# Mean of gathered embedding rows per user, projected with a bias

A Trainium2 kernel in raw Bass, and a series of changes to it. Each change is traced through the code, then its result is given.

For each of eight tiles of 128 users, DVE sorts the ids, and the Pool queue gathers 26 table rows per user into a ring of twelve `rows` slots, plus up to 14 more through compacted `rest_rows` gathers; for a tile whose extras do not fit there, a branch takes all of them instead. PE sums tile 0's columns and some of tiles 1 and 2 in the PSUM tensor `turned` through diagonal masks, and DVE sums the others in `sums`. The mean is transposed and split into `mean_hi` and `mean_lo`, and each 500-column load of the weights into `w_hi` and `w_lo`. A unit pairs one load with one tile and takes three products in one of six `acc` banks, which ACT or DVE copies to `stage` for SP to store. PE, ACT, DVE and SP run the same unit list `units`, Pool runs the columns, and explicit semaphores order the buffers between engines.

## The inputs

The reference program's inputs, by name, type and shape:

~~~text
r_sequence_ids: int32 [1024, 200]
L0_rec_emb_table: float32 [12500, 512]
L0_rec_proj_w: float32 [512, 12500]
L0_rec_proj_b: float32 [12500]
~~~

## The kernel

This version passes the check below.

~~~python
import concourse.bass as bass
from concourse import mybir
from contextlib import ExitStack
def mean_embedding_projection(nc, ids, table, proj, bias, out, FAST=26,
                              JOIN=(0, 10, 14, 17, 20, 22, 24, 26)):
    F32, F32R, BF16 = mybir.dt.float32, mybir.dt.float32r, mybir.dt.bfloat16
    I32, U32 = mybir.dt.int32, mybir.dt.uint32
    ALU, ACT, AX = mybir.AluOpType, mybir.ActivationFunctionType, mybir.AxisListType
    P = 128
    USERS, SEQ = ids.shape
    ITEMS, HID = table.shape
    TILES = USERS // P
    K = HID // P
    TOP = 8
    BW = 500
    NB = ITEMS // BW
    BACK = 1
    TURNS = TOP // BACK
    ROUNDS = 5
    SORTED = ROUNDS * TOP
    REST = SORTED - FAST
    REST_AT = 14
    LISTED = -(-FAST // TOP) * TOP
    RAW, SPLIT, BIAS, ROWS, PLACED, BANKS = 2, 5, 4, 12, 2, 6
    CH = 2
    ON_PE, DIAGS = ((0, FAST), (18, FAST), (24, FAST)), 4
    RAW_MORE, MORE_LOADS = 2, 16
    ACT_TILES, BOTH_TILES = 1, 5
    PART_AT = (0, 32, 64)
    BIAS_ROWS = PART_AT[-1] + NB
    COLS = FAST * TILES
    GROUP, STAGE = 1, 11
    AGAIN = LISTED - FAST
    MORE = -(-(SEQ - FAST) // TOP)
    KEY_OPS = 4
    SORT_OPS = KEY_OPS + 2 * ROUNDS
    SORT_NEXT, SELECT_NEXT = (1, 5, 9, 13, 17), 19
    TURN_AHEAD, MEAN_AHEAD, REST_AHEAD, SUM_AHEAD = 1, 3, 3, 3
    RAW_AT = TILES * (SEQ + -(-(SEQ - FAST) // TOP))
    VALUES, PLACE, TOTALS, BEFORE = P, P + REST, 2 * P, 2 * P + 2 * TILES
    assert NB * BW == ITEMS and FAST % CH == 0 and ROWS % CH == 0 and STAGE * GROUP * BW >= TILES * SEQ
    assert len(SORT_NEXT) == ROUNDS and PLACE < TOTALS
    assert NB <= PART_AT[1] and BIAS_ROWS <= P
    start = [max(0, q - (SPLIT - 1)) if t else 0 for t, q in enumerate(JOIN)]
    LOADS = start[-1] + NB
    steps = []
    for q in range(LOADS):
        for t in range(1, TILES):
            if JOIN[t] == q:
                steps += [(x, t, 1) for x in range(start[t], q)]
        here = [t for t in range(TILES) if JOIN[t] <= q < start[t] + NB]
        steps.append((q, here[0], len(here)))
    units = [(q, first + m) for q, first, n in steps for m in range(n)]
    UNITS = len(units)
    assert UNITS == TILES * NB
    first_unit = [min(r for r, (x, _) in enumerate(units) if x == q) for q in range(LOADS)]
    last_unit = [max(r for r, (x, _) in enumerate(units) if x == q) for q in range(LOADS)]
    joined = [min(r for r, (_, x) in enumerate(units) if x == t) for t in range(TILES)]
    stores, at = [], 0
    for q, first, n in steps:
        for m in range(0, n, GROUP):
            stores.append((at + m, q, first + m, min(GROUP, n - m)))
        at += n
    by_act = [r < joined[ACT_TILES] or r < joined[BOTH_TILES] and r % 2 == 0 for r in range(UNITS)]
    nth_moved = [sum(by_act[x] == by_act[r] for x in range(r)) for r in range(UNITS)]
    late = sorted({units[r][0] for r in range(UNITS) if not by_act[r]})
    late_first = [min(r for r, (x, _) in enumerate(units) if x == q and not by_act[r]) for q in late]
    late_last = [max(r for r, (x, _) in enumerate(units) if x == q and not by_act[r]) for q in late]
    pe_columns = [range(*ON_PE[t]) if t < len(ON_PE) else range(0) for t in range(TILES)]
    by_pe = [j in pe_columns[t] for t in range(TILES) for j in range(FAST)]
    nth = [sum(by_pe[x] == by_pe[c] for x in range(c)) for c in range(COLS)]
    dve_last = [max((c for c in range(FAST * t, FAST * (t + 1)) if not by_pe[c]), default=None) for t in range(TILES)]
    assert all(at % CH == 0 for pair in ON_PE for at in pair)
    GATHER_LEAD, PAUSE_AT = 5, 4
    def column_due(c):
        t, j = divmod(c, FAST)
        if by_pe[c]:
            return joined[t] - 2 - (FAST - 1 - j) // 3
        begin, end = joined[t - 1] - 2 if t > 1 else 0, joined[t] - SUM_AHEAD
        return begin + (end - begin) * j // (dve_last[t] - FAST * t)
    ONCE = RAW + RAW_MORE
    raw_slot = [q if q <= ONCE else (q - 1) % ONCE if q < MORE_LOADS else q % RAW for q in range(LOADS)]
    raw_turn = [sum(raw_slot[x] == raw_slot[q] for x in range(q + 1)) for q in range(LOADS)]
    raw_last = [max((x for x in range(q) if raw_slot[x] == raw_slot[q]), default=None) for q in range(LOADS)]
    assert MORE_LOADS < JOIN[TILES // 2] and RAW_AT + BW <= (STAGE - K) * BW
    split_due = [None] * SPLIT + [min(last_unit[q - SPLIT] + 1, first_unit[q] - 1) for q in range(SPLIT, LOADS)]
    w_view = proj.rearrange("(k p) n -> p k n", p=P)
    out_view = out.rearrange("(m p) n -> p m n", p=P)
    ids_view = ids.rearrange("(m p) s -> p m s", p=P)
    bias_view = bias.rearrange("(b n) -> b n", n=BW)
    ctx = ExitStack()
    with ctx:
        def sb(name, shape, dt):
            return ctx.enter_context(nc.sbuf_tensor(name, shape, dt))
        def sem(name):
            return ctx.enter_context(nc.semaphore(name))
        ids_sb = sb("ids_sb", [P, TILES, SEQ], I32)
        shift = sb("shift", [P, SEQ], F32)
        key = sb("key", [P, SEQ], F32)
        top = sb("top", [P, TILES, SORTED], F32)
        index = sb("index", [P, TILES, SORTED], U32)
        count = sb("count", [P, TILES], F32)
        count1 = sb("count1", [P, TILES], F32)
        inv_count = sb("inv_count", [P, TILES], F32)
        limit = sb("limit", [P, MORE], I32)
        ones = sb("ones", [P, 1], F32)
        zero = sb("zero", [P, 1], F32)
        hit = sb("hit", [1, TILES, MORE], F32)
        rounds_f = sb("rounds_f", [1, 2 * TILES], F32)
        need = sb("need", [1, 2 * TILES], I32)
        many = sb("many", [P, 2 * TILES], BF16)
        fits = sb("fits", [P, TILES], F32)
        misses = sb("misses", [P, TILES], F32)
        rest = sb("rest", [P, TILES], BF16)
        before = sb("before", [P, TILES], F32)
        through = sb("through", [P, TILES], F32)
        ones_b = sb("ones_b", [P, P], BF16)
        earlier = sb("earlier", [P, P], BF16)
        slot_col = sb("slot_col", [P, 1], I32)
        slots = sb("slots", [P, P], F32)
        own_slot = sb("own_slot", [P, 1], F32)
        select = sb("select", [P, P], F32)
        mask = sb("mask", [P, TILES, FAST], F32)
        diag = sb("diag", [P, DIAGS, P], F32)
        bias_parts = sb("bias_parts", [BIAS_ROWS, BW], BF16)
        pick = sb("pick", [BIAS_ROWS, NB], BF16)
        placed = sb("placed", [P, PLACED, P], F32)
        rank = sb("rank", [P, 1], F32)
        chosen = sb("chosen", [P, REST], F32)
        value = sb("value", [P, 1], F32)
        rest_index = sb("rest_index", [P, TILES], U32)
        rest_rows = sb("rest_rows", [P, HID], F32)
        rest_mean = sb("rest_mean", [P, HID], F32)
        rows = sb("rows", [P, ROWS, HID], F32)
        mean = sb("mean", [P, HID], F32)
        ident = sb("ident", [P, P], F32)
        with ExitStack() as over_means:
            raw_more = []
            for part in ("hi", "lo"):
                over_means.enter_context(nc.sbuf_tensor(f"before_raw_{part}", [P, TILES // 2, K * P], F32))
                raw_more.append(over_means.enter_context(nc.sbuf_tensor(f"raw_at_{part}", [P, K, BW], F32)))
                over_means.enter_context(nc.sbuf_tensor(f"behind_raw_{part}", [P, TILES // 2 * K * P - K * BW], F32))
        mean_hi = sb("mean_hi", [P, TILES, K * P], F32R)
        mean_lo = sb("mean_lo", [P, TILES, K * P], F32R)
        fb_key = sb("fb_key", [P, SEQ + AGAIN], F32)
        fb_top = sb("fb_top", [P, TOP], F32)
        fb_index = sb("fb_index", [P, TOP], U32)
        fb_rows = sb("fb_rows", [P, BACK, HID], F32)
        w_raw = sb("w_raw", [P, RAW, K, BW], F32)
        with ExitStack() as over_halves:
            last_halves = []
            for part in ("hi", "lo"):
                over_halves.enter_context(nc.sbuf_tensor(f"before_diags_{part}", [P, SPLIT - 1, K, BW], F32))
                last_halves.append(over_halves.enter_context(nc.sbuf_tensor(f"diags_at_{part}", [P, K * BW], F32)))
        w_hi = sb("w_hi", [P, SPLIT, K, BW], F32R)
        w_lo = sb("w_lo", [P, SPLIT, K, BW], F32R)
        bias_sb = sb("bias_sb", [P, BIAS, BW], F32)
        stage = sb("stage", [P, STAGE, GROUP, BW], F32)
        slot_row = diag[:, 0].bitcast(I32)
        first_diags = [half[:, P * i:P * (i + 1)] for half in last_halves for i in range(K * BW // P)]
        start_area = stage[:].rearrange("p g m n -> p (g m n)")
        valid = start_area[:, 0:TILES * SEQ].rearrange("p (t s) -> p t s", t=TILES)
        over = start_area[:, TILES * SEQ:TILES * (SEQ + MORE)].rearrange("p (t r) -> p t r", t=TILES)
        raw_once = start_area[:, (STAGE - K) * BW:].rearrange("p (k n) -> p k n", k=K)
        bias_raw = start_area[0:BIAS_ROWS, RAW_AT:RAW_AT + BW]
        acc = ctx.enter_context(nc.psum_tensor("acc", [P, BANKS, 512], F32))
        turned = ctx.enter_context(nc.psum_tensor("turned", [P, K * P], F32))
        sums = ctx.enter_context(nc.psum_tensor("sums", [P, HID], F32))
        overs = sums[0:1]
        first_list = acc[:, BANKS - 1]
        s_ids0 = sem("first_ids_loaded")
        s_ids = sem("ids_loaded")
        s_const = sem("constants_set")
        s_ident = sem("identity_built")
        s_sort = sem("sort_steps")
        s_index = sem("index_ready")
        s_totals = sem("totals_summed")
        s_before = sem("places_summed")
        s_select = sem("select_steps")
        s_listed = sem("rests_listed")
        s_placed = sem("places_ready")
        s_slot = sem("slot_steps")
        s_rest_index = sem("rest_index_ready")
        s_rest_zeroed = sem("rest_rows_zeroed")
        s_rest_rows = sem("rest_rows_gathered")
        s_rest = sem("rests_summed")
        s_rest_mean = sem("rest_means_ready")
        s_count = sem("count_steps")
        s_overs = sem("overs_summed")
        s_need = sem("needs_ready")
        s_zeroed = sem("rows_zeroed")
        s_rows = [sem(f"rows_gathered{i}") for i in range(ROWS)]
        s_added = sem("columns_added_by_tensor")
        s_summed = sem("columns_summed")
        s_cleared = sem("sums_cleared")
        s_mean = sem("means_ready")
        s_turned = sem("means_turned")
        s_mean_hi = sem("mean_hi_ready")
        s_mean_lo = sem("mean_lo_ready")
        s_fb = [sem(f"branch_steps{t}") for t in range(TILES)]
        s_fb_go = sem("branch_index_ready")
        s_fb_rows = sem("branch_rows_gathered")
        s_pool_passed = sem("pool_passed")
        s_dve_passed = sem("dve_passed")
        s_raw = [sem(f"w_loaded{i}") for i in range(RAW + RAW_MORE + 1)]
        s_bias = [sem(f"bias_loaded{i}") for i in range(BIAS)]
        s_w_hi = sem("w_hi_ready")
        s_w_lo = sem("w_lo_ready")
        s_product = sem("products_done")
        s_moved_by_act = sem("banks_freed_by_act")
        s_moved_by_dve = sem("banks_freed_by_dve")
        s_masks = sem("masks_ready")
        s_diag = sem("diagonals_ready")
        s_bias_zero = sem("bias_rows_zeroed")
        s_bias_raw = sem("bias_rows_loaded")
        s_bias_hi = sem("bias_high_ready")
        s_bias_parts = sem("bias_split_steps")
        s_pick = sem("pick_steps")
        s_stored = [sem(f"stored{i}") for i in range(STAGE)]
        block = ctx.enter_context(nc.Block())
        def further(engine, t):
            return engine.value_load(need[0:1, t + TILES:t + TILES + 1], min_val=0, max_val=MORE)
        def further_before(engine, t):
            return engine.value_load(need[0:1, t:t + 1], min_val=0, max_val=MORE * TILES)
        def wait_moved(engine, r):
            engine.wait_ge(s_moved_by_act if by_act[r] else s_moved_by_dve, nth_moved[r] + 1)
        def wait_used(engine, c):
            engine.wait_ge(s_added if by_pe[c] else s_summed, nth[c] + 1)
        def raw(q):
            if raw_slot[q] == ONCE:
                return raw_once
            return w_raw[:, raw_slot[q]] if raw_slot[q] < RAW else raw_more[raw_slot[q] - RAW][:]
        def diagonal_of(c):
            return first_diags[c] if c < FAST else diag[:, nth[c] % DIAGS]
        def list_of(t):
            return turned if t else first_list
        @block.sync
        def _(sp):
            def load_w(q):
                if raw_last[q] is not None:
                    sp.wait_ge(s_w_lo, raw_last[q] + 1)
                sp.dma_start(raw(q), w_view[:, :, bass.ts(q % NB, BW)]).then_inc(s_raw[raw_slot[q]], 16)
            def load_bias(i):
                if i >= BIAS:
                    wait_moved(sp, late_last[i - BIAS])
                sp.dma_start(bias_sb[:, i % BIAS], bias_view[late[i] % NB:late[i] % NB + 1].to_broadcast([P, BW])).then_inc(
                    s_bias[i % BIAS], 16)
            def store(g):
                r, q, first, n = stores[g]
                wait_moved(sp, r + n - 1)
                sp.dma_start(out_view[:, first:first + n, bass.ts(q % NB, BW)],
                             stage[:, g % STAGE, 0:n]).then_inc(s_stored[g % STAGE], 16)
            sp.dma_start(ids_sb[:, 0], ids_view[:, 0]).then_inc(s_ids0, 16)
            sp.dma_start(ids_sb[:, 1:], ids_view[:, 1:]).then_inc(s_ids, 16)
            for q in range(RAW):
                load_w(q)
            sp.wait_ge(s_bias_zero, 1)
            for at in PART_AT:
                sp.dma_start(bias_raw[at:at + NB], bias_view).then_inc(s_bias_raw, 16)
            first_loads = [q for q in range(LOADS) if raw_last[q] is None or raw_last[q] < SPLIT]
            for q in first_loads[RAW:]:
                load_w(q)
                if q == ONCE:
                    for i in range(BIAS):
                        load_bias(i)
            sp.wait_ge(s_bias_parts, 3)
            for r in range(UNITS):
                for g in range(len(stores)):
                    if stores[g][0] + stores[g][3] - 1 == r:
                        store(g)
                for q in range(len(first_loads), LOADS):
                    if split_due[raw_last[q]] == r:
                        load_w(q)
                for i in range(BIAS, len(late)):
                    if r == late_last[i - BIAS]:
                        load_bias(i)
            for i in range(STAGE):
                sp.wait_ge(s_stored[i], 16 * len(range(i, len(stores), STAGE)))
        @block.gpsimd
        def _(pool):
            def alone():
                pool.sem_inc(s_pool_passed, 1)
            pool.memset(ident[:], 0.0).then_inc(s_ident, 1)
            pool.wait_ge(s_ident, 1)
            pool.affine_select(out=ident[:], in_=ident[:], compare_op=ALU.not_equal, fill=1.0, base=0,
                               pattern=[[-1, P]], channel_multiplier=1).then_inc(s_ident, 1)
            pool.iota(limit[:], pattern=[[TOP, MORE]], base=FAST, channel_multiplier=0).then_inc(s_ident, 1)
            pool.iota(slot_row, pattern=[[1, P]], base=0, channel_multiplier=0).then_inc(s_ident, 1)
            pool.iota(slot_col[:], pattern=[[1, 1]], base=0, channel_multiplier=1).then_inc(s_ident, 1)
            pool.memset(ones_b[:], 1.0).then_inc(s_ident, 1)
            pool.wait_ge(s_ident, 6)
            pool.affine_select(out=earlier[:], in_=ones_b[:], compare_op=ALU.is_ge, fill=0.0, base=-1,
                               pattern=[[1, P]], channel_multiplier=-1).then_inc(s_ident, 1)
            def gather(dst, column):
                return pool.indirect_dma_start(
                    out=dst, out_offset=None, in_=table,
                    in_offset=bass.IndirectOffsetOnAxis(ap=column, axis=0),
                    bounds_check=ITEMS - 1, oob_is_err=False)
            for t in range(TILES):
                for j in range(FAST):
                    c = FAST * t + j
                    if j == REST_AT:
                        pool.wait_ge(s_rest_index, t + 1)
                        if t:
                            pool.wait_ge(s_rest, t)
                        else:
                            pool.wait_ge(s_rest_zeroed, 1)
                        alone()
                        gather(rest_rows[:], rest_index[:, t:t + 1]).then_inc(s_rest_rows, 16)
                    if j % TOP == 0:
                        pool.wait_ge(s_index, ROUNDS * t + j // TOP + 1)
                    if c % CH == 0:
                        if c < ROWS:
                            pool.wait_ge(s_zeroed, c // CH + 1)
                        else:
                            wait_used(pool, c - ROWS + CH - 1)
                        if c == FAST + PAUSE_AT:
                            pool.wait_ge(s_mean_lo, 1)
                        if t > 1 and column_due(c) > GATHER_LEAD:
                            wait_moved(pool, column_due(c) - GATHER_LEAD - 1)
                        alone()
                    elif j % TOP == 0:
                        alone()
                    gather(rows[:, c % ROWS], index[:, t, j:j + 1]).then_inc(s_rows[c % ROWS], 16)
                pool.wait_ge(s_need, 1)
                rounds = further(pool, t)
                with pool.If(rounds > 0):
                    rounds_before = further_before(pool, t)
                    with pool.Fori(0, rounds) as r:
                        for turn in range(TURNS):
                            pool.wait_ge(s_fb_go, TURNS * (rounds_before + r) + (turn + 1))
                            alone()
                            for c in range(BACK):
                                gather(fb_rows[:, c], fb_index[:, BACK * turn + c:BACK * turn + c + 1]).then_inc(
                                    s_fb_rows, 16)
        @block.scalar
        def _(act):
            def clear(g):
                nc.scalar.activation(rows[:, CH * g:CH * (g + 1)].rearrange("p c d -> p (c d)"),
                                     zero[:, 0:1].to_broadcast([P, CH * HID]), ACT.Copy).then_inc(s_zeroed, 1)
            def diagonal(c):
                if nth[c] >= len(pe_columns[0]) + DIAGS:
                    act.wait_ge(s_added, nth[c] - DIAGS + 1)
                t, j = divmod(c, FAST)
                nc.scalar.activation(diagonal_of(c), ident[:], ACT.Copy, scale=mask[:, t, j:j + 1]).then_inc(s_diag, 1)
            def move_out(r):
                g = max(x for x in range(len(stores)) if stores[x][0] <= r)
                if r == stores[g][0] and g >= STAGE:
                    act.wait_ge(s_stored[g % STAGE], 16 * (g // STAGE))
                act.wait_ge(s_product, r + 1)
                nc.scalar.activation(stage[:, g % STAGE, r - stores[g][0]], acc[:, r % BANKS, 0:BW],
                                     ACT.Copy).then_inc(s_moved_by_act, 1)
            def w_high(q):
                if q >= SPLIT:
                    act.wait_ge(s_product, last_unit[q - SPLIT] + 1)
                if q == SPLIT - 1:
                    act.wait_ge(s_added, len(pe_columns[0]))
                act.wait_ge(s_raw[raw_slot[q]], 16 * raw_turn[q])
                nc.scalar.activation(w_hi[:, q % SPLIT], raw(q), ACT.Copy).then_inc(s_w_hi, 1)
            def mean_high(t):
                act.wait_ge(s_turned, t + 1)
                if t == TILES // 2:
                    act.wait_ge(s_w_lo, MORE_LOADS)
                nc.scalar.activation(mean_hi[:, t], turned[:], ACT.Copy).then_inc(s_mean_hi, 1)
            def place(t):
                act.wait_ge(s_rest_index, t + 1)
                nc.scalar.activation(placed[:, t % PLACED], list_of(t)[:, 0:P], ACT.Copy).then_inc(s_placed, 1)
            def rest_share(t):
                if t < len(ON_PE):
                    act.wait_ge(s_added, sum(len(x) for x in pe_columns[0:t + 1]))
                act.wait_ge(s_rest, t + 1)
                nc.scalar.activation(rest_mean[:], turned[:], ACT.Copy,
                                     scale=inv_count[:, t:t + 1]).then_inc(s_rest_mean, 1)
            act.wait_ge(s_const, 1)
            for g in range(ROWS // CH):
                clear(g)
            nc.scalar.activation(rest_rows[:], zero[:, 0:1].to_broadcast([P, HID]), ACT.Copy).then_inc(s_rest_zeroed, 1)
            w_high(0)
            act.wait_ge(s_masks, 2)
            for c in pe_columns[0][0:8]:
                diagonal(c)
            w_high(1)
            act.wait_ge(s_bias_raw, 16 * len(PART_AT))
            nc.scalar.activation(bias_parts[:], bias_raw, ACT.Copy).then_inc(s_bias_hi, 1)
            for c in pe_columns[0][8:]:
                diagonal(c)
            place(0)
            w_high(2)
            w_high(3)
            rest_share(0)
            mean_high(0)
            w_high(4)
            for r in range(UNITS):
                if r in joined[:-1]:
                    place(joined.index(r) + 1)
                if r + TURN_AHEAD in joined[1:]:
                    mean_high(joined.index(r + TURN_AHEAD))
                for t in range(1, TILES):
                    if r + (2 if t < len(ON_PE) else REST_AHEAD) == joined[t]:
                        rest_share(t)
                for c in range(FAST, COLS):
                    if by_pe[c] and column_due(c) == r + 1:
                        diagonal(c)
                for q in range(SPLIT, LOADS):
                    if split_due[q] == r:
                        w_high(q)
                if by_act[r]:
                    move_out(r)
        @block.vector
        def _(dve):
            def alone():
                dve.sem_inc(s_dve_passed, 1)
            def keys(dst, t, step, at):
                dve.tensor_scalar(shift[:], ids_sb[:, t], 0.0, float(ITEMS), ALU.is_lt, ALU.mult).then_inc(step, 1)
                dve.wait_ge(step, at + 1)
                dve.tensor_tensor(dst, shift[:], ids_sb[:, t], ALU.add).then_inc(step, 1)
                dve.wait_ge(step, at + 2)
                dve.tensor_scalar(dst, dst, 0.0, -1.0, ALU.max, ALU.mult).then_inc(step, 1)
                dve.wait_ge(step, at + 3)
                dve.tensor_scalar(dst, dst, float(ITEMS), 0.0, ALU.add, ALU.max).then_inc(step, 1)
                dve.wait_ge(step, at + 4)
            def sort(t, r):
                at = SORT_OPS * t
                if r == 0:
                    keys(key[:], t, s_sort, at)
                eight = top[:, t, TOP * r:TOP * (r + 1)]
                dve.max(eight, key[:]).then_inc(s_sort, 1)
                dve.wait_ge(s_sort, at + KEY_OPS + 2 * r + 1)
                dve.tensor_scalar(index[:, t, TOP * r:TOP * (r + 1)], eight, -1.0, float(ITEMS),
                                  ALU.mult, ALU.add).then_inc(s_index, 1)
                dve.match_replace(key[:], eight, key[:], -1.0).then_inc(s_sort, 1)
                dve.wait_ge(s_sort, at + KEY_OPS + 2 * r + 2)
            def add_further(t):
                rounds = further(dve, t)
                with dve.If(rounds > 0):
                    rounds_before = further_before(dve, t)
                    keys(fb_key[:, 0:SEQ], t, s_fb[t], 0)
                    at = KEY_OPS
                    for r in range(LISTED // TOP):
                        dve.max(fb_top[:], fb_key[:, 0:SEQ]).then_inc(s_fb[t], 1)
                        dve.wait_ge(s_fb[t], at + 2 * r + 1)
                        dve.match_replace(fb_key[:, 0:SEQ], fb_top[:], fb_key[:, 0:SEQ], -1.0).then_inc(s_fb[t], 1)
                        dve.wait_ge(s_fb[t], at + 2 * r + 2)
                    at += 2 * (LISTED // TOP) + 1
                    dve.tensor_copy(fb_key[:, SEQ:], fb_top[:, TOP - AGAIN:]).then_inc(s_fb[t], 1)
                    dve.wait_ge(s_fb[t], at)
                    per_round = TOP + 2
                    with dve.Fori(0, rounds) as r:
                        step = per_round * r + at
                        dve.max(fb_top[:], fb_key[:]).then_inc(s_fb[t], 1)
                        dve.wait_ge(s_fb[t], step + 1)
                        alone()
                        dve.match_replace(fb_key[:], fb_top[:], fb_key[:], -1.0).then_inc(s_fb[t], 1)
                        dve.tensor_scalar(fb_index[:], fb_top[:], -1.0, float(ITEMS), ALU.mult, ALU.add)
                        for turn in range(TURNS):
                            dve.memset(fb_rows[:], 0.0).then_inc(s_fb_go, 1)
                            done = TURNS * (rounds_before + r) + (turn + 1)
                            dve.wait_ge(s_fb_rows, 16 * BACK * done)
                            for c in range(BACK):
                                dve.tensor_tensor(sums[:], sums[:], fb_rows[:, c], ALU.add).then_inc(s_fb[t], 1)
                                dve.wait_ge(s_fb[t], step + (2 + BACK * turn + c + 1))
                            alone()
            def add_column(c):
                t, j = divmod(c, FAST)
                dve.wait_ge(s_rows[c % ROWS], 16 * (c // ROWS + 1))
                if j == 0:
                    dve.wait_ge(s_mean, t)
                    dve.tensor_scalar(sums[:], rows[:, c % ROWS], mask[:, t, j:j + 1], None, ALU.mult).then_inc(s_summed, 1)
                else:
                    dve.wait_ge(s_summed, nth[c])
                    dve.scalar_tensor_tensor(sums[:], rows[:, c % ROWS], mask[:, t, j:j + 1], sums[:], ALU.mult,
                                             ALU.add).then_inc(s_summed, 1)
            def choose(t):
                if t:
                    dve.wait_ge(s_listed, t)
                dve.tensor_scalar(select[:], slots[:], through[:, t:t + 1], None, ALU.is_lt).then_inc(s_select, 1)
                dve.wait_ge(s_select, 2 * t + 1)
                dve.scalar_tensor_tensor(select[:], slots[:], before[:, t:t + 1], select[:], ALU.is_ge,
                                         ALU.mult).then_inc(s_select, 1)
            def fill_slots(t):
                dve.wait_ge(s_listed, t + 1)
                dve.tensor_scalar(rank[:], list_of(t)[:, PLACE:PLACE + 1], -1.0, own_slot[:], ALU.mult, ALU.add).then_inc(s_slot, 1)
                dve.wait_ge(s_slot, 3 * t + 1)
                dve.scalar_tensor_tensor(chosen[:], slots[:, 0:REST], rank[:], list_of(t)[:, VALUES:VALUES + REST],
                                         ALU.is_equal, ALU.mult).then_inc(s_slot, 1)
                dve.wait_ge(s_slot, 3 * t + 2)
                dve.tensor_reduce(value[:], chosen[:], AX.X, ALU.add).then_inc(s_slot, 1)
                dve.wait_ge(s_slot, 3 * t + 3)
                dve.tensor_scalar(rest_index[:, t:t + 1], value[:], -1.0, float(ITEMS),
                                  ALU.mult, ALU.add).then_inc(s_rest_index, 1)
            def sum_further(t):
                if t:
                    dve.wait_ge(s_summed, nth[dve_last[t]] + 1)
                else:
                    dve.memset(sums[:], 0.0).then_inc(s_cleared, 1)
                    dve.wait_ge(s_cleared, 1)
                add_further(t)
            def mean_of(t):
                if t:
                    dve.wait_ge(s_turned, t)
                dve.wait_ge(s_rest_mean, t + 1)
                dve.scalar_tensor_tensor(mean[:], sums[:], inv_count[:, t:t + 1], rest_mean[:], ALU.mult,
                                         ALU.add).then_inc(s_mean, 1)
            def mean_low(t):
                dve.wait_ge(s_mean_hi, t + 1)
                dve.tensor_tensor(mean_lo[:, t], turned[:], mean_hi[:, t].bitcast(F32), ALU.subtract).then_inc(
                    s_mean_lo, 1)
            def w_low(q):
                dve.wait_ge(s_w_hi, q + 1)
                half = K // 2
                dve.tensor_tensor(w_lo[:, q % SPLIT, 0:half], raw(q)[:, 0:half],
                                  w_hi[:, q % SPLIT, 0:half].bitcast(F32), ALU.subtract)
                dve.tensor_tensor(w_lo[:, q % SPLIT, half:], raw(q)[:, half:],
                                  w_hi[:, q % SPLIT, half:].bitcast(F32), ALU.subtract).then_inc(s_w_lo, 1)
            def move_out(r):
                q, _ = units[r]
                g = max(x for x in range(len(stores)) if stores[x][0] <= r)
                i = late.index(q)
                if r == late_first[i]:
                    dve.wait_ge(s_bias[i % BIAS], 16 * (i // BIAS + 1))
                if r == stores[g][0] and g >= STAGE:
                    dve.wait_ge(s_stored[g % STAGE], 16 * (g // STAGE))
                dve.wait_ge(s_product, r + 1)
                dve.tensor_tensor(stage[:, g % STAGE, r - stores[g][0]], acc[:, r % BANKS, 0:BW],
                                  bias_sb[:, i % BIAS], ALU.add).then_inc(s_moved_by_dve, 1)
            dve.memset(zero[:], 0.0).then_inc(s_const, 1)
            dve.memset(ones[:], 1.0).then_inc(s_const, 1)
            dve.memset(bias_raw, 0.0).then_inc(s_bias_zero, 1)
            dve.wait_ge(s_ids0, 16)
            for r in range(ROUNDS):
                sort(0, r)
            dve.wait_ge(s_ids, 16)
            dve.tensor_scalar(valid, ids_sb[:], float(ITEMS), None, ALU.is_lt).then_inc(s_count, 1)
            dve.wait_ge(s_count, 1)
            dve.tensor_reduce(count[:], valid, AX.X, ALU.add).then_inc(s_count, 1)
            dve.wait_ge(s_count, 2)
            dve.tensor_scalar(many[:, 0:TILES], count[:], -float(FAST), 0.0, ALU.add, ALU.max).then_inc(s_count, 1)
            dve.tensor_scalar(many[:, TILES:], count[:], float(SORTED), None, ALU.is_gt).then_inc(s_count, 1)
            dve.tensor_scalar(count1[:], count[:], 1.0, None, ALU.max).then_inc(s_count, 1)
            dve.wait_ge(s_ident, 7)
            dve.tensor_tensor(over, count[:].rearrange("p (t o) -> p t o", o=1).to_broadcast([P, TILES, MORE]),
                              limit[:].rearrange("p (o r) -> p o r", o=1).to_broadcast([P, TILES, MORE]),
                              ALU.is_gt).then_inc(s_count, 1)
            dve.tensor_copy(slots[:], slot_row).then_inc(s_masks, 1)
            dve.wait_ge(s_masks, 1)
            dve.tensor_tensor(mask[:], count[:].rearrange("p (t o) -> p t o", o=1).to_broadcast([P, TILES, FAST]),
                              slots[:, 0:FAST].rearrange("p (o j) -> p o j", o=1).to_broadcast([P, TILES, FAST]),
                              ALU.is_gt).then_inc(s_masks, 1)
            dve.tensor_copy(own_slot[:], slot_col[:])
            dve.wait_ge(s_count, 5)
            dve.reciprocal(inv_count[:], count1[:]).then_inc(s_count, 1)
            dve.wait_ge(s_totals, 1)
            dve.tensor_scalar(misses[:], first_list[:, TOTALS + TILES:TOTALS + 2 * TILES], 0.5, None, ALU.is_lt).then_inc(s_count, 1)
            dve.wait_ge(s_count, 8)
            dve.scalar_tensor_tensor(fits[:], first_list[:, TOTALS:TOTALS + TILES], P + 0.5, misses[:], ALU.is_lt,
                                     ALU.mult).then_inc(s_count, 1)
            dve.wait_ge(s_count, 9)
            dve.tensor_tensor(rest[:], many[:, 0:TILES], fits[:], ALU.mult).then_inc(s_count, 1)
            dve.tensor_scalar(misses[:], fits[:], -1.0, 1.0, ALU.mult, ALU.add).then_inc(s_count, 1)
            dve.wait_ge(s_overs, 1)
            dve.tensor_scalar(hit[:].rearrange("o t r -> o (t r)"), overs[0:1, 0:TILES * MORE], 1.0, None,
                              ALU.min).then_inc(s_count, 1)
            dve.wait_ge(s_before, 1)
            dve.tensor_copy(before[:], first_list[:, BEFORE:BEFORE + TILES]).then_inc(s_count, 1)
            dve.wait_ge(s_count, 13)
            dve.tensor_tensor(through[:], before[:], rest[:], ALU.add).then_inc(s_count, 1)
            dve.wait_ge(s_count, 14)
            choose(0)
            dve.tensor_tensor(hit[:], hit[:], misses[0:1].rearrange("o (t r) -> o t r", r=1).to_broadcast([1, TILES, MORE]),
                              ALU.mult).then_inc(s_count, 1)
            fill_slots(0)
            low, lowest = (slice(at, at + NB) for at in PART_AT[1:])
            dve.tensor_tensor(pick[:], ident[0:BIAS_ROWS, 0:NB], ident[0:BIAS_ROWS, low], ALU.add).then_inc(s_pick, 1)
            dve.wait_ge(s_pick, 1)
            dve.tensor_tensor(pick[:], pick[:], ident[0:BIAS_ROWS, lowest], ALU.add).then_inc(s_pick, 1)
            dve.wait_ge(s_count, 15)
            dve.memset(rounds_f[:, 0:1], 0.0)
            for t in range(1, TILES):
                dve.tensor_reduce(rounds_f[:, t:t + 1], hit[:, 0:t].rearrange("o t r -> o (t r)"), AX.X, ALU.add)
            dve.tensor_reduce(rounds_f[:, TILES:], hit[:], AX.X, ALU.add).then_inc(s_count, 1)
            dve.wait_ge(s_count, 16)
            dve.tensor_copy(need[:], rounds_f[:]).then_inc(s_need, 1)
            dve.wait_ge(s_need, 1)
            w_low(0)
            w_low(1)
            for r in range(ROUNDS):
                sort(1, r)
            dve.wait_ge(s_bias_hi, 1)
            dve.tensor_tensor(bias_parts[low], bias_raw[low], bias_parts[low], ALU.subtract)
            dve.tensor_tensor(bias_raw[lowest], bias_raw[lowest], bias_parts[lowest], ALU.subtract).then_inc(s_bias_parts, 1)
            dve.wait_ge(s_bias_parts, 1)
            dve.tensor_copy(bias_parts[lowest], bias_raw[lowest]).then_inc(s_bias_parts, 1)
            dve.wait_ge(s_bias_parts, 2)
            dve.tensor_tensor(bias_parts[lowest], bias_raw[lowest], bias_parts[lowest], ALU.subtract).then_inc(
                s_bias_parts, 1)
            choose(1)
            w_low(2)
            sum_further(0)
            w_low(3)
            for r in range(ROUNDS):
                sort(2, r)
            mean_of(0)
            mean_low(0)
            for c in range(FAST, FAST + 4):
                add_column(c)
            fill_slots(1)
            w_low(4)
            for r in range(UNITS):
                if not by_act[r]:
                    move_out(r)
                if r and r in joined[:-1]:
                    fill_slots(joined.index(r) + 1)
                for q in range(SPLIT, LOADS):
                    if split_due[q] == r:
                        w_low(q)
                for t in range(1, len(ON_PE)):
                    if r + 2 == joined[t]:
                        mean_of(t)
                for c in range(FAST, COLS):
                    if not by_pe[c] and column_due(c) == r and c >= FAST + 4:
                        add_column(c)
                        t, j = divmod(c, FAST)
                        if 1 < t and t + 1 < TILES and j in SORT_NEXT:
                            sort(t + 1, SORT_NEXT.index(j))
                        if t + 1 < TILES and j == (SELECT_NEXT if t > 1 else 15):
                            choose(t + 1)
                for t in range(1, TILES):
                    if r + MEAN_AHEAD == joined[t]:
                        sum_further(t)
                        if t >= len(ON_PE):
                            mean_of(t)
                if r + TURN_AHEAD + 1 in joined[1:]:
                    mean_low(joined.index(r + TURN_AHEAD + 1))
        @block.tensor
        def _(pe):
            def turn(t):
                pe.wait_ge(s_mean, t + 1)
                if t:
                    pe.wait_ge(s_mean_lo, t)
                for k in range(K):
                    last = nc.tensor.transpose(turned[:, k * P:(k + 1) * P], mean[:, k * P:(k + 1) * P], ident[:])
                last.then_inc(s_turned, 1)
            def list_rest(t):
                pe.wait_ge(s_select, 2 * t + 2)
                if t:
                    pe.wait_ge(s_mean_lo, t)
                place_in = list_of(t)
                nc.tensor.transpose(place_in[:, 0:P], select[:], ident[:])
                nc.tensor.matmul(place_in[:, VALUES:VALUES + REST], select[:], top[:, t, FAST:SORTED], start=True, stop=True)
                nc.tensor.matmul(place_in[:, PLACE:PLACE + 1], select[:], before[:, t:t + 1],
                                 start=True, stop=True).then_inc(s_listed, 1)
            def sum_rest(t):
                pe.wait_ge(s_placed, t + 1)
                pe.wait_ge(s_rest_rows, 16 * (t + 1))
                nc.tensor.matmul(turned[:], placed[:, t % PLACED], rest_rows[:], start=t > 0,
                                 stop=t >= len(ON_PE)).then_inc(s_rest, 1)
            def sum_column(c):
                t, j = divmod(c, FAST)
                pe.wait_ge(s_rows[c % ROWS], 16 * (c // ROWS + 1))
                pe.wait_ge(s_diag, nth[c] + 1)
                nc.tensor.matmul(turned[:], diagonal_of(c), rows[:, c % ROWS], start=j == 0,
                                 stop=j == FAST - 1).then_inc(s_added, 1)
            pe.wait_ge(s_count, 6)
            pe.wait_ge(s_const, 2)
            pe.wait_ge(s_ident, 7)
            nc.tensor.matmul(first_list[:, TOTALS:TOTALS + 2 * TILES], ones_b[:], many[:], start=True, stop=True).then_inc(s_totals, 1)
            nc.tensor.matmul(overs[0:1, 0:TILES * MORE], ones[:], start_area[:, TILES * SEQ:TILES * (SEQ + MORE)],
                             start=True, stop=True).then_inc(s_overs, 1)
            pe.wait_ge(s_count, 10)
            nc.tensor.matmul(first_list[:, BEFORE:BEFORE + TILES], earlier[:], rest[:], start=True, stop=True).then_inc(s_before, 1)
            pe.wait_ge(s_count, 14)
            list_rest(0)
            for c in pe_columns[0]:
                if c == FAST - CH:
                    sum_rest(0)
                sum_column(c)
            turn(0)
            pe.wait_ge(s_bias_parts, 3)
            pe.wait_ge(s_pick, 2)
            for r in range(UNITS):
                for t in range(1, TILES):
                    if r == (column_due(FAST * t + ON_PE[t][0]) if t < len(ON_PE) else joined[t] - REST_AHEAD):
                        sum_rest(t)
                for c in range(FAST, COLS):
                    if by_pe[c] and column_due(c) == r:
                        sum_column(c)
                if r + TURN_AHEAD in joined[1:]:
                    turn(joined.index(r + TURN_AHEAD))
                q, t = units[r]
                if r == first_unit[q]:
                    pe.wait_ge(s_w_lo, q + 1)
                if r >= BANKS:
                    wait_moved(pe, r - BANKS)
                bank = acc[:, r % BANKS, 0:BW]
                if r == joined[t]:
                    pe.wait_ge(s_mean_hi, t + 1)
                for part in range(3):
                    if r == joined[t] and part == 2:
                        pe.wait_ge(s_mean_lo, t + 1)
                    for k in range(K):
                        hi, lo = (x[:, t, k * P:(k + 1) * P] for x in (mean_hi, mean_lo))
                        high, low = (x[:, q % SPLIT, k] for x in (w_hi, w_lo))
                        first, second = ((hi, high), (hi, low), (lo, high))[part]
                        last = nc.tensor.matmul(bank, first, second, start=part + k == 0,
                                                stop=part == 2 and k == K - 1 and not by_act[r])
                if r in joined[:-1]:
                    list_rest(t + 1)
                if by_act[r]:
                    last = nc.tensor.matmul(bank, pick[:, q % NB:q % NB + 1].to_broadcast([BIAS_ROWS, P]), bias_parts[:],
                                            start=False, stop=True)
                last.then_inc(s_product, 1)
_INS = ["r_sequence_ids", "L0_rec_emb_table", "L0_rec_proj_w", "L0_rec_proj_b"]
def kernel(**inputs):
    import numpy as _np
    import concourse.bacc as _bacc
    from concourse import mybir as _mybir
    from concourse.bass_utils import run_bass_kernel_spmd as _run
    nc = _bacc.Bacc("TRN2", target_bir_lowering=False, num_devices=1)
    arrays, args = {}, []
    for name in _INS:
        a = _np.ascontiguousarray(inputs[name])
        arrays[f"in_{name}_dram"] = a
        args.append(nc.dram_tensor(f"in_{name}_dram", a.shape, _mybir.dt.from_np(a.dtype), kind="ExternalInput").ap())
    shape = (arrays["in_r_sequence_ids_dram"].shape[0], arrays["in_L0_rec_proj_w_dram"].shape[1])
    args.append(nc.dram_tensor("out_0_dram", shape, _mybir.dt.float32, kind="ExternalOutput").ap())
    mean_embedding_projection(nc, *args)
    r = _run(nc, [arrays], core_ids=[0])
    return r.results[0]["out_0_dram"]
~~~

## The check

Each version is built for the chip and then run in the instruction-level simulator with its race detector on. The run must end, and the outputs must be finite and agree with the reference within bounds. A version can fail by a data race (a PSUM bank conflict among them), a semaphore race, a deadlock, NaN or inf, wrong values, a read of memory that it has not written, or a refusal by the build. The simulator fills memory that was never written with NaN and refuses most reads of bytes that still belong to an earlier tile.

## Change 1, to the kernel above

~~~diff
--- before.py
+++ after.py
@@ -71,11 +71,11 @@
     nth = [sum(by_pe[x] == by_pe[c] for x in range(c)) for c in range(COLS)]
     dve_last = [max((c for c in range(FAST * t, FAST * (t + 1)) if not by_pe[c]), default=None) for t in range(TILES)]
     assert all(at % CH == 0 for pair in ON_PE for at in pair)
-    GATHER_LEAD, PAUSE_AT = 5, 4
+    GATHER_LEAD = 5
     def column_due(c):
         t, j = divmod(c, FAST)
         if by_pe[c]:
-            return joined[t] - 2 - (FAST - 1 - j) // 3
+            return joined[t] - 2
         begin, end = joined[t - 1] - 2 if t > 1 else 0, joined[t] - SUM_AHEAD
         return begin + (end - begin) * j // (dve_last[t] - FAST * t)
     ONCE = RAW + RAW_MORE
@@ -185,6 +185,7 @@
         s_rest_rows = sem("rest_rows_gathered")
         s_rest = sem("rests_summed")
         s_rest_mean = sem("rest_means_ready")
+        s_further_mean = sem("first_further_mean_ready")
         s_count = sem("count_steps")
         s_overs = sem("overs_summed")
         s_need = sem("needs_ready")
@@ -314,8 +315,6 @@
                             pool.wait_ge(s_zeroed, c // CH + 1)
                         else:
                             wait_used(pool, c - ROWS + CH - 1)
-                        if c == FAST + PAUSE_AT:
-                            pool.wait_ge(s_mean_lo, 1)
                         if t > 1 and column_due(c) > GATHER_LEAD:
                             wait_moved(pool, column_due(c) - GATHER_LEAD - 1)
                         alone()
~~~

The change makes every `by_pe` column of a tile due at `joined[t] - 2`, drops the Pool queue's `s_mean_lo` pause in the gather loop, and declares a semaphore `s_further_mean`. Two things are to be checked: whether `diagonal` and `sum_column` can pass all these columns through the `DIAGS` slots without waiting on each other in a circle, and whether `wait_used` alone orders each gather behind its `rows` slot's last reader.

`ON_PE` gives tile 1 the columns 18 to 25, `nth` 26 to 33, and tile 2 the columns 24 and 25, `nth` 34 and 35. With `joined[1]` 10 and `joined[2]` 22, they fall due at units 8 and 20. In its turn for unit 7, ACT builds `nth` 26 to 29 without a wait, and `nth` 30 to 33 wait for `s_added` 27 to 30. PE gets to these columns after unit 7, which needs `wait_moved` only for unit 1, and `place(1)` stands at ACT's unit 0. Column `nth` 26 then frees the slot of `nth` 30, and so on in order. Tile 2's pair needs 31 and 32, both passed at unit 8. No circle forms.

An even gather `c` reuses the slots of `c - 12` and `c - 11`. The assert on `ON_PE` keeps such a pair on one engine, so `nth[c - 11] + 1` counts both readers. At column 30, where the pause stood, `wait_used` asks `s_added` for 20, which covers columns 18 and 19. `rest_rows` has its own `s_rest` wait, and `s_further_mean` is used nowhere.

Verdict: it passes the check.

Result: the version passed the check.

## Change 2, to the kernel above

~~~diff
--- before.py
+++ after.py
@@ -45,11 +45,12 @@
     LOADS = start[-1] + NB
     steps = []
     for q in range(LOADS):
-        for t in range(1, TILES):
-            if JOIN[t] == q:
-                steps += [(x, t, 1) for x in range(start[t], q)]
         here = [t for t in range(TILES) if JOIN[t] <= q < start[t] + NB]
-        steps.append((q, here[0], len(here)))
+        if q in JOIN[1:]:
+            steps.append((q, here[0], len(here) - 1))
+            steps += [(x, here[-1], 1) for x in range(start[here[-1]], q + 1)]
+        else:
+            steps.append((q, here[0], len(here)))
     units = [(q, first + m) for q, first, n in steps for m in range(n)]
     UNITS = len(units)
     assert UNITS == TILES * NB
~~~

The change reorders `steps` so that, at a load where a tile joins, the older tiles use that load first and the new tile then runs its backlog through it. Two things are to be checked: whether each `w_hi` and `w_lo` slot keeps its load until `last_unit`, and whether each `bias_sb` slot is released by `late_last[i - BIAS]` before the unit `late_first[i]` needs it.

A joining tile's backlog reaches back to `start[t]`, four loads, so every unit of load `x` lies in a step from `x` to `x + 4`. The `w_hi` and `w_lo` slot next takes load `x + 5`, first used in step `x + 5`, and `w_high` waits for `last_unit[q - SPLIT] + 1` products. That place holds.

`late` begins 6, 8 and then runs 10, 11, 12 and on, so with four slots `bias_sb` slot 0 passes from load 16 (index 8) to load 20 (index 12). For `NB` above 20, tiles 0 to 3 use load 20 as units 51 to 54, and tile 4's backlog 16 to 20 follows as units 55 to 59. Units 51 and 55 are odd and go to DVE: `late_first[12]` is 51 and `late_last[8]` is 55.

`move_out(51)` waits for `s_bias[0]` at 64, and three loads have brought 48. The fourth, `load_bias(12)`, stands in SP's turn 55, behind the store of unit 51. That store waits for `s_moved_by_dve` at 21; the count is 20, and unit 51 is the twenty-first. SP and DVE wait for each other.

Verdict: it deadlocks.

Result: the version deadlocked.

~~~text
DeadlockException: Deadlock detected!
simulate(): machine quiescent with 5 timeline(s) still parked — deadlock:
  Core 0: DVE waits for SP, SP waits for DVE.
  The program has branches, so an instruction said to be still to come may never run.
  Core 0: DVE is stuck at I-4091 (EventSemaphore, just before kernel.py:525): bias_loaded0 (Sem157) is 48 and must be >= 64. SP I-235 (DMACopy, kernel.py:247) would add 16, but comes 5 instructions after I-225, where SP is stuck; 6 more instructions would add to it.
  Core 0: SP is stuck at I-225 (DMACopy, kernel.py:252): banks_freed_by_dve (Sem165) is 20 and must be >= 21. DVE I-4092 (TensorTensor, kernel.py:525) would add 1, but comes 1 instruction after I-4091, where DVE is stuck; 139 more instructions would add to it.
[cut]
~~~

## Change 3, to the kernel above

~~~diff
--- before.py
+++ after.py
@@ -314,8 +314,6 @@
                             pool.wait_ge(s_zeroed, c // CH + 1)
                         else:
                             wait_used(pool, c - ROWS + CH - 1)
-                        if c == FAST + PAUSE_AT:
-                            pool.wait_ge(s_mean_lo, 1)
                         if t > 1 and column_due(c) > GATHER_LEAD:
                             wait_moved(pool, column_due(c) - GATHER_LEAD - 1)
                         alone()
~~~

The change removes the Pool queue's wait on `s_mean_lo` before the gather of column `FAST + PAUSE_AT`, leaving the other waits of the gather loop as they are. Two things are to be checked: whether `wait_used` orders every later gather behind the last read of its `rows` slot, and whether `s_rest_index` and `s_rest` order the second gather into `rest_rows` behind `sum_rest(0)`.

Gathers go out in pairs, and before an even `c` of at least 12 Pool calls `wait_used(pool, c - ROWS + CH - 1)`, that is for column `c - 11`. The pair `c - 12`, `c - 11` last read the two slots and is summed on one engine, as the assert on `ON_PE` demands, so the count covers both. Columns 30, 32, 34 and 36 wait for `s_added` 20, 22, 24 and 26. Column 38 waits for `s_summed` 2, which `add_column(27)` raises, and DVE issues that after `mean_low(0)`. Without the pause Pool can be ahead by columns 30 to 37, each behind its reader.

`sum_rest(0)` reads `rest_rows` and raises `s_rest` to 1 when its matmul completes. At column 40, which is `j == REST_AT` of tile 1, Pool waits for `s_rest_index` 2 and `s_rest` 1 before it gathers into `rest_rows` again. Both waits can be met: PE issues `sum_rest(0)` before column 24, and `fill_slots(1)` comes on DVE after `add_column` for columns 26 to 29, all gathered before column 40.

Verdict: it passes the check.

Result: the version passed the check.

## Change 4, on top of change 1

~~~diff
--- before.py
+++ after.py
@@ -185,7 +185,6 @@
         s_rest_rows = sem("rest_rows_gathered")
         s_rest = sem("rests_summed")
         s_rest_mean = sem("rest_means_ready")
-        s_further_mean = sem("first_further_mean_ready")
         s_count = sem("count_steps")
         s_overs = sem("overs_summed")
         s_need = sem("needs_ready")
@@ -368,7 +367,7 @@
                 if t < len(ON_PE):
                     act.wait_ge(s_added, sum(len(x) for x in pe_columns[0:t + 1]))
                 act.wait_ge(s_rest, t + 1)
-                nc.scalar.activation(rest_mean[:], turned[:], ACT.Copy,
+                nc.scalar.activation(mean[:], turned[:], ACT.Copy,
                                      scale=inv_count[:, t:t + 1]).then_inc(s_rest_mean, 1)
             act.wait_ge(s_const, 1)
             for g in range(ROWS // CH):
~~~

The change removes the declaration of `s_further_mean` and makes `rest_share` write its scaled copy of `turned` into `mean` instead of `rest_mean`. Two things are to be checked: whether the write of `mean` in `rest_share(t)` comes after the transposes of `turn(t - 1)` have read it, and whether the `rest_mean` operand of `mean_of` holds the tile's rest share when it is read.

`rest_share(t)` waits for `s_rest` at `t + 1`, which `sum_rest(t)` raises. That matmul waits for `s_placed` at `t + 1`; `place(t)` waits for `s_rest_index`, `fill_slots(t)` for `s_listed`, and `list_rest(t)` for `s_mean_lo` at `t`. `mean_low(t - 1)` raises that count only after `mean_high(t - 1)`, which waits for `s_turned` at `t`. The last transpose of `turn(t - 1)` raises `s_turned`, so the transposes have read `mean` before ACT writes it. This place holds.

In the version it starts from, one line wrote `rest_mean`: the activation in `rest_share`. That line now names `mean[:]`, and no other instruction writes `rest_mean`, though its `sb` declaration stays. `mean_of` still adds it: `inv_count[:, t:t + 1], rest_mean[:], ALU.mult`. The first call, `mean_of(0)` after `sort(2, r)`, waits for `s_rest_mean` 1. The wait is met, because ACT still raises that semaphore, and DVE then reads a buffer with no bytes written. The rest share in `mean` is no operand and is overwritten as the output. On a chip the mean would take in whatever bytes that memory holds.

Verdict: it reads memory that it has not written, or goes out of bounds.

Result: the version read memory that it had not written, or went out of bounds.

~~~text
RuntimeError: Attempt to read data for sbuf tensor rest_mean (id: 42) accessed memory that's uninitialized
~~~

## Change 5, to the kernel above

~~~diff
--- before.py
+++ after.py
@@ -21,7 +21,7 @@
     REST = SORTED - FAST
     REST_AT = 14
     LISTED = -(-FAST // TOP) * TOP
-    RAW, SPLIT, BIAS, ROWS, PLACED, BANKS = 2, 5, 4, 12, 2, 6
+    RAW, SPLIT, BIAS, ROWS, PLACED, BANKS = 2, 5, 5, 12, 2, 6
     CH = 2
     ON_PE, DIAGS = ((0, FAST), (18, FAST), (24, FAST)), 4
     RAW_MORE, MORE_LOADS = 2, 16
@@ -45,11 +45,12 @@
     LOADS = start[-1] + NB
     steps = []
     for q in range(LOADS):
-        for t in range(1, TILES):
-            if JOIN[t] == q:
-                steps += [(x, t, 1) for x in range(start[t], q)]
         here = [t for t in range(TILES) if JOIN[t] <= q < start[t] + NB]
-        steps.append((q, here[0], len(here)))
+        if q in JOIN[1:]:
+            steps.append((q, here[0], len(here) - 1))
+            steps += [(x, here[-1], 1) for x in range(start[here[-1]], q + 1)]
+        else:
+            steps.append((q, here[0], len(here)))
     units = [(q, first + m) for q, first, n in steps for m in range(n)]
     UNITS = len(units)
     assert UNITS == TILES * NB
@@ -75,7 +76,7 @@
     def column_due(c):
         t, j = divmod(c, FAST)
         if by_pe[c]:
-            return joined[t] - 2 - (FAST - 1 - j) // 3
+            return joined[t] - 2
         begin, end = joined[t - 1] - 2 if t > 1 else 0, joined[t] - SUM_AHEAD
         return begin + (end - begin) * j // (dve_last[t] - FAST * t)
     ONCE = RAW + RAW_MORE
@@ -130,7 +131,6 @@
         value = sb("value", [P, 1], F32)
         rest_index = sb("rest_index", [P, TILES], U32)
         rest_rows = sb("rest_rows", [P, HID], F32)
-        rest_mean = sb("rest_mean", [P, HID], F32)
         rows = sb("rows", [P, ROWS, HID], F32)
         mean = sb("mean", [P, HID], F32)
         ident = sb("ident", [P, P], F32)
@@ -369,7 +369,7 @@
                 if t < len(ON_PE):
                     act.wait_ge(s_added, sum(len(x) for x in pe_columns[0:t + 1]))
                 act.wait_ge(s_rest, t + 1)
-                nc.scalar.activation(rest_mean[:], turned[:], ACT.Copy,
+                nc.scalar.activation(mean[:], turned[:], ACT.Copy,
                                      scale=inv_count[:, t:t + 1]).then_inc(s_rest_mean, 1)
             act.wait_ge(s_const, 1)
             for g in range(ROWS // CH):
@@ -499,7 +499,7 @@
                 if t:
                     dve.wait_ge(s_turned, t)
                 dve.wait_ge(s_rest_mean, t + 1)
-                dve.scalar_tensor_tensor(mean[:], sums[:], inv_count[:, t:t + 1], rest_mean[:], ALU.mult,
+                dve.scalar_tensor_tensor(mean[:], sums[:], inv_count[:, t:t + 1], mean[:], ALU.mult,
                                          ALU.add).then_inc(s_mean, 1)
             def mean_low(t):
                 dve.wait_ge(s_mean_hi, t + 1)
~~~

The change runs a joining tile's backlog after the older tiles' units, raises `BIAS` to 5, makes `by_pe` columns due at `joined[t] - 2`, and keeps the rest share in `mean`, without `rest_mean`. Two things are to be checked: whether `rest_share(t)` writes `mean` only after `turn(t - 1)` has read it, and whether each `bias_sb` slot is released before `late_first` of its next load.

`rest_share(t)` waits for `s_rest` at `t + 1`, raised by `sum_rest(t)`, which waits for `s_placed`. `place(t)` waits for `s_rest_index`, `fill_slots(t)` for `s_listed`, `list_rest(t)` for `s_mean_lo` at `t`; that count follows `mean_high(t - 1)` and its wait for `s_turned` at `t`, raised by the last transpose of `turn(t - 1)`. So `mean` has been read before ACT writes it. `mean_of(t)` waits for `s_rest_mean` at `t + 1`, reads and writes `mean` element by element, and `turn(t)` reads only after `s_mean` at `t + 1`.

Since `start[t]` lies four loads back, every unit of load `x` lies in a step from `x` to `x + 4`. `late` is sorted without repeats, so `late[i - 5]` is at most `late[i] - 5`, and its last unit lies in a step before the first unit of `late[i]`. Load 16, index 8, takes slot 3 from load 11, index 3: `late_last` is 25 and `late_first` 33. SP issues `load_bias(i)` in turn `late_last[i - BIAS]`, ahead of every store that needs unit `late_first[i]`.

Verdict: it passes the check.

Result: the version passed the check.

## Change 6, on top of change 1

~~~diff
--- before.py
+++ after.py
@@ -72,6 +72,7 @@
     dve_last = [max((c for c in range(FAST * t, FAST * (t + 1)) if not by_pe[c]), default=None) for t in range(TILES)]
     assert all(at % CH == 0 for pair in ON_PE for at in pair)
     GATHER_LEAD = 5
+    LATE_LOAD, REST_FIRST_AT = 7, 18
     def column_due(c):
         t, j = divmod(c, FAST)
         if by_pe[c]:
@@ -260,6 +261,8 @@
                 sp.dma_start(bias_raw[at:at + NB], bias_view).then_inc(s_bias_raw, 16)
             first_loads = [q for q in range(LOADS) if raw_last[q] is None or raw_last[q] < SPLIT]
             for q in first_loads[RAW:]:
+                if q == LATE_LOAD:
+                    sp.wait_ge(s_rows[(FAST - 1) % ROWS], 16 * ((FAST - 1) // ROWS + 1))
                 load_w(q)
                 if q == ONCE:
                     for i in range(BIAS):
@@ -386,7 +389,6 @@
             place(0)
             w_high(2)
             w_high(3)
-            rest_share(0)
             mean_high(0)
             w_high(4)
             for r in range(UNITS):
@@ -494,10 +496,16 @@
                     dve.memset(sums[:], 0.0).then_inc(s_cleared, 1)
                     dve.wait_ge(s_cleared, 1)
                 add_further(t)
+            def first_mean():
+                dve.tensor_scalar(rest_mean[:], sums[:], inv_count[:, 0:1], None, ALU.mult).then_inc(s_further_mean, 1)
+                dve.wait_ge(s_further_mean, 1)
+                dve.wait_ge(s_rest, 1)
+                dve.wait_ge(s_added, len(pe_columns[0]))
+                dve.scalar_tensor_tensor(mean[:], turned[:], inv_count[:, 0:1], rest_mean[:], ALU.mult,
+                                         ALU.add).then_inc(s_mean, 1)
             def mean_of(t):
-                if t:
-                    dve.wait_ge(s_turned, t)
-                dve.wait_ge(s_rest_mean, t + 1)
+                dve.wait_ge(s_turned, t)
+                dve.wait_ge(s_rest_mean, t)
                 dve.scalar_tensor_tensor(mean[:], sums[:], inv_count[:, t:t + 1], rest_mean[:], ALU.mult,
                                          ALU.add).then_inc(s_mean, 1)
             def mean_low(t):
@@ -598,7 +606,7 @@
             w_low(3)
             for r in range(ROUNDS):
                 sort(2, r)
-            mean_of(0)
+            first_mean()
             mean_low(0)
             for c in range(FAST, FAST + 4):
                 add_column(c)
~~~

The change forms tile 0's mean in a new `first_mean` reading `turned` directly, drops `rest_share(0)`, lowers the `s_rest_mean` count in `mean_of`, and delays load `LATE_LOAD` behind a `s_rows` wait. Two things are to be checked: whether `rest_mean` holds the right tile's value at each read under the new counts, and whether column `FAST - 1` can be gathered without the delayed loads.

`first_mean` writes `rest_mean` from `sums`, waits for `s_further_mean`, and reads it with `turned` after `s_rest` 1 and `s_added` 26, when tile 0's 26 columns and its rest are summed. `rest_share(1)` overwrites `rest_mean` after `s_rest` 2; `sum_rest(1)` stands on PE behind `turn(0)`, which waits for the `s_mean` 1 that `first_mean` raises. Without `rest_share(0)`, `rest_share(t)` brings `s_rest_mean` to `t`, the count `mean_of(t)` asks for, and `rest_share(t + 1)` follows `turn(t)` and its `s_mean` wait. ACT reads `turned` first in `mean_high(0)`, after `s_turned` 1, so it does not meet DVE's read of that bank.

SP's wait is `s_rows[1]` at 48: columns 1, 13 and 25. Column 25 goes out with 24, behind `s_added` 14. The diagonals before that need `w_high(0)`, `w_high(1)` and `s_bias_raw`, served by loads 0 and 1 and the bias rows, all issued before this loop. Column 14 needs `fill_slots(0)`, which DVE issues ahead of `w_low(0)`. None of this uses load 7 or 8, so SP passes the wait.

Verdict: it passes the check.

Result: the version passed the check.
